# A change to a kernel

A Trainium2 kernel in raw Bass. Each change is traced through the code before it is run; then its result is given, and at the end why.

## The inputs

From the reference program:

~~~python
kernel_name = 'mk_seq_postln_d1_jaxref_r4_e8e2b7'
~~~

The reference program's inputs, by name, type and shape:

~~~text
L0_attn_x: float32 [8, 512, 256]
L0_attn_Wk: float32 [256, 256]
L0_attn_Wq: float32 [256, 256]
L0_attn_Wv: float32 [256, 256]
L0_attn_Wo: float32 [256, 256]
L0_attn_bo: float32 [256]
L0_attn_kln_g: float32 [16]
L0_attn_kln_b: float32 [16]
L0_attn_qln_g: float32 [16]
L0_attn_qln_b: float32 [16]
L0_ffn_router_w: float32 [8, 256]
L0_ffn_router_b: float32 [8]
L0_ffn_temperature: float32 [1]
L0_ffn_wg: float32 [8, 256, 512]
L0_ffn_wp: float32 [8, 256, 512]
L0_ffn_wo: float32 [8, 512, 256]
~~~

## The kernel

This version passes the check below. Parts that the changes do not touch are left out, as marked.

~~~python
from contextlib import ExitStack
import concourse.bass as bass
from concourse import mybir
P = 128
NB, T, EMB = 8, 512, 256
H, D = 16, 16
E, FF, K = 8, 512, 2
TT = T // P
NT = NB * TT
EC = EMB // P
FC = FF // P
HH = H // 2
# ... lines 13 to 17 left out
SLOT_TILES = NB * T * K // P + E
SLOTS = SLOT_TILES * P
HOTS = 8
# ... lines 21 to 24 left out
AX = mybir.AxisListType.X
# ... lines 26 to 29 left out
U32 = mybir.dt.uint32
MAXB = 6
# ... lines 32 to 35 left out
STB = 3
def at_least(engine, semaphore, value):
    if not isinstance(value, int) or value > 0:
        engine.wait_ge(semaphore, value)
# ... lines 40 to 57 left out
        self.engine, self.semaphore, self.count = engine, semaphore, count
# ... lines 59 to 62 left out
def layer(nc, x, Wk, Wq, Wv, Wo, bo, kln_g, kln_b, qln_g, qln_b, router_w, router_b,
# ... lines 64 to 67 left out
    x1_tiles = x1_dram.rearrange("(b t p) e -> b p t e", b=NB, p=P)
    ys_dram = nc.dram_tensor("ys_dram", [NB * T * K + SLOTS, EMB], F32, kind="Internal").ap()
    with ExitStack() as ctx:
        def sb(name, shape, dt=F32, where=ctx):
            return where.enter_context(nc.sbuf_tensor(name, shape, dt))
        def bank(name, shape=(P, 512), dt=F32, where=ctx):
            return where.enter_context(nc.psum_tensor(name, list(shape), dt))
# ... lines 75 to 82 stand in the diff
        ident_b = sb("ident_b", [P, P], BF16)
        ones = sb("ones", [P, P])
        ones_b = sb("ones_b", [P, P], BF16)
        before_b = sb("before_b", [P, P], BF16)
        mask_ij = sb("mask_ij", [P, P], BF16)
        mask_ji = sb("mask_ji", [P, P], BF16)
        eps_col = sb("eps_col", [P, 1])
# ... lines 90 to 123 left out
        headsT = a("headsT", [P, 2, T])
        y_stats = a("y_stats", [P, TT, 6])
        y_mv = a("y_mv", [P, TT, 2])
        yn = [a(f"yn{i}", [P, TT]) for i in range(5)]
        y_rstd = a("y_rstd", [P, TT])
        x1T = headsT
# ... lines 130 to 141 stand in the diff
        col_diag = f("col_diag", [NB * E, NB * E])
        gates = f("gates", [P, NT, E])
        best = f("best", [P, NT, 8])
        best_at = f("best_at", [P, NT, 8], U32)
        best_atf = f("best_atf", [P, NT, K])
        expert_iota = f("expert_iota", [P, E])
        chosen = [f(f"chosen{k}", [P, NT, E]) for k in range(K)]
        chosen_b = f("chosen_b", [P, NT, E], BF16)
        counts = f("counts", [P, NT, E])
        scan = [f(f"scan{i}", [P, NT, E]) for i in range(2)]
        n_tiles_i = f("n_tiles_i", [P, E], I32)
        n_tiles_j = f("n_tiles_j", [P, E], I32)
# ... lines 154 to 159 stand in the diff
        slot_i = f("slot_i", [P, K, NT], I32)
# ... lines 161 to 167 stand in the diff
        unfilled_row = f("unfilled_row", [P, SLOT_TILES])
        unfilled = f("unfilled", [P, SLOT_TILES])
        send_to = f("send_to", [P, SLOT_TILES], U32)
        token_of = f("token_of", [P, SLOT_TILES], U32)
        top_sum = f("top_sum", [P, NT])
        top_gate = f("top_gate", [P, NT, K])
        tile_iota = f("tile_iota", [P, SLOT_TILES])
# ... lines 175 to 200 stand in the diff
        pv_bank = bank("pv_bank", where=psum_a)
        prep_bank = [bank(f"prep_bank{i}", where=psum_a) for i in range(PREPB)]
        out_bank = bank("out_bank", where=psum_a)
        other_bank = st_bank + [pv_bank]
        g_bank, p_bank, h_bank, y_bank = other_bank
        x_bank = prep_bank[0]
# ... lines 207 to 212 left out
        experts_loaded = sem("experts_loaded")
# ... lines 214 to 255 left out
        iotas_ready = sem("iotas_ready")
        x1_loaded = sem("x1_loaded")
        tile_equal = sem("tile_equal")
        tile_coded = sem("tile_coded")
        row_hot_v = sem("row_hot_v")
        row_apart = sem("row_apart")
# ... lines 262 to 265 left out
        x_at_ready = sem("x_at_ready")
        y_at_ready = sem("y_at_ready")
        slots_ready = sem("slots_ready")
        tiles_ready = sem("tiles_ready")
# ... lines 270 to 275 stand in the diff
        hid_ready = sem("hid_ready")
        hid_turned = sem("hid_turned")
        hidT_ready = sem("hidT_ready")
        yo_full = sem("yo_full")
# ... lines 280 to 407 left out
        def note_maxima(b, half, p, some=range(MAXB)):
# ... lines 409 to 441 left out
        def out_done(engine, step, after=1):
            engine.wait_ge(out_taken, step[0] + after)
        def prep_done(engine, step):
            _, k, uses = step
            engine.wait_ge(prep_taken[k], uses + 1)
        def row_hots(engine, i, op):
            some = slice(i * HOTS, (i + 1) * HOTS)
            rows = slot_row[:, :, :].rearrange("p k t -> p (k t)")[:, some]
            return engine.tensor_tensor(row_hot[:, some, :], rows.unsqueeze(2).broadcast_to([P, HOTS, P]),
                                        row_iota[:, :].unsqueeze(1).broadcast_to([P, HOTS, P]), op)
        def scale_shift(engine, s, gained, shifted, u):
            v = normed[:, :, s * P:(s + 1) * P].rearrange("p t (h d) -> p t h d", d=D)
            engine.tensor_tensor(v, v, gains[:, s:s + 1, :].unsqueeze(2).broadcast_to([P, TT, HH, D]),
                                 ALU.mult).then_inc(gained, 1)
            engine.wait_ge(gained, u + 1)
            engine.tensor_tensor(v, v, shifts[:, s:s + 1, :].unsqueeze(2).broadcast_to([P, TT, HH, D]),
                                 ALU.add).then_inc(shifted, 1)
        block = ctx.enter_context(nc.Block())
        @block.sync
        def _(sp):
            for i, w in enumerate((Wq, Wk, Wv, Wo)):
                sp.dma_start(w_rows[:, i, :, :], w.rearrange("(c p) e -> p c e", p=P)).then_inc(inputs_loaded, 16)
            sp.dma_start(x_in[:, :, :], x_tiles[0]).then_inc(x_loaded, 16)
            sp.dma_start(rw_rows[:, :], router_w).then_inc(inputs_loaded, 16)
            rows = ((gains[:, 0, :], qln_g), (gains[:, 1, :], kln_g), (shifts[:, 0, :], qln_b),
                    (shifts[:, 1, :], kln_b), (bo_row[:, :], bo), (rb_row[:, :], router_b))
            for to, row in rows:
                sp.dma_start(to, row.partition_broadcast(P)).then_inc(inputs_loaded, 16)
            sp.dma_start(temp_col[:, :], temperature.partition_broadcast(P)).then_inc(inputs_loaded, 16)
            sp.dma_start(x_res[:, :, :], x_tiles[0]).then_inc(res_loaded, 16)
            def load_x(b):
                sp.wait_ge(prep_full, prep("x", b.after(-1), 0, EC - 1)[0] + 1)
# ... lines 474 to 479 left out
            def save_x1(b):
                sp.wait_ge(x1_ready, TT * (b.at + 1))
                sp.dma_start(x1_tiles[bass.ds(b.at, 1)].rearrange("o p t e -> (o p) t e"), x1).then_inc(
                    x1_saved, 16)
            load_x(Batch(1))
            with sp.Fori(1, NB - 1) as at:
                load_x(Batch(at, 2).after(1))
                load_residual(Batch(at, 2))
                save_x1(Batch(at, 2).after(-1))
            load_residual(Batch(NB - 1))
            save_x1(Batch(NB - 2))
# ... lines 491 to 500 stand in the diff
            for par in range(2):
                sp.wait_ge(yo_sent[par], 16 * (SLOT_TILES // 2))
            y_rows = ys_dram[0:NB * T * K, :].rearrange("(t p k) e -> t p k e", p=P, k=K)
            def load_two(g, half):
                for j in range(4):
                    n = half * 4 + j
                    if g is not None:
                        sp.wait_ge(comb_b, 4 * (g - 2) + j + 1)
# ... lines 509 to 511 left out
            def store(g, half):
                for j in range(4):
                    n = half * 4 + j
                    sp.wait_ge(comb_ready, 4 * g + j + 1)
                    sp.dma_start(out_tiles[bass.ds(4 * g + j, 1)].rearrange("o p e -> (o p) e"),
                                 scaled_z[n][:, :]).then_inc(stored[n], 16)
# ... lines 518 to 525 left out
            for n in range(8):
                sp.wait_ge(stored[n], 16 * (GROUPS // 2))
        @block.gpsimd
        def _(pool):
# ... lines 530 to 537 left out
            pool.affine_select(out=ident[:, :], in_=ident[:, :], compare_op=ALU.not_equal, fill=1.0, base=0,
                               pattern=[[-1, P]], channel_multiplier=1).then_inc(consts_ready, 1)
            pool.affine_select(out=mask_ij[:, :], in_=mask_ij[:, :], compare_op=ALU.is_ge, fill=MASKED, base=0,
                               pattern=[[-1, P]], channel_multiplier=1).then_inc(consts_ready, 1)
            pool.affine_select(out=mask_ji[:, :], in_=mask_ji[:, :], compare_op=ALU.is_ge, fill=MASKED, base=0,
                               pattern=[[1, P]], channel_multiplier=-1).then_inc(consts_ready, 1)
            pool.affine_select(out=before_b[:, :], in_=ones_b[:, :], compare_op=ALU.is_gt, fill=0.0, base=0,
                               pattern=[[1, P]], channel_multiplier=-1).then_inc(consts_ready, 1)
# ... lines 546 to 554 left out
            def project(b, half):
# ... lines 556 to 559 left out
                pool.tensor_tensor(squares[:, :, :], raw[:, :, :], raw[:, :, :], ALU.mult).then_inc(squares_ready, 1)
# ... lines 561 to 565 left out
            def heads_of(b, half, g):
                if half == 1 and g == 0:
                    pool.wait_ge(res_loaded, 16 * (b.at + 1))
                    pool.tensor_tensor(x_res, x_res, bo_row[:, :].unsqueeze(1).broadcast_to([P, TT, EMB]),
                                       ALU.add).then_inc(res_ready, 1)
            pool.wait_ge(w_ready, 3)
# ... lines 572 to 577 stand in the diff
                      allow_small_or_imprecise_dtypes=True).then_inc(iotas_ready, 1)
            pool.iota(row_iota[:, :], [[1, P]], base=0, channel_multiplier=0,
                      allow_small_or_imprecise_dtypes=True).then_inc(iotas_ready, 1)
# ... lines 581 to 592 stand in the diff
                pool.wait_ge(x_at_ready, t + 1)
                pool.sem_inc(send_passed, 1)
                at_least(pool, xg_turned, t - 3)
                pool.sem_inc(send_passed, 1)
                pool.indirect_dma_start(xg[k][:, :], None, x1_dram,
                                        bass.IndirectOffsetOnAxis(x_at[k][:, 0:1], 0)).then_inc(xg_loaded[k], 16)
            def send(t, par, n):
                at_least(pool, yo_sent[par], 16 * n)
                pool.tensor_copy(y_at[par][:, :], send_to[:, bass.ds(t, 1)]).then_inc(y_at_ready, 1)
# ... lines 602 to 605 left out
                pool.indirect_dma_start(ys_dram, bass.IndirectOffsetOnAxis(y_at[par][:, 0:1], 0),
                                        y_out[par][:, :], None).then_inc(yo_sent[par], 16)
# ... lines 608 to 620 left out
        def _(act):
            act.preload_act_table_set("natural_log_exp_and_others")
            def take_x(b):
                for c in range(EC):
                    n, k, _ = prep("x", b, 0, c)
                    act.wait_ge(prep_full, n + 1)
                    act.copy(xT[:, c, :], prep_bank[k][:, :]).then_inc(prep_taken[k], 1)
            def project(b, half):
                u = 2 * b.at + half
                at_least(act, normed_ready, u)
                for i in range(TT // 2):
                    n, k, _ = prep("project", b, half, i)
                    act.wait_ge(prep_full, n + 1)
                    act.copy(raw[:, 2 * i:2 * i + 2, :], prep_bank[k][:, :].rearrange("p (t n) -> p t n", t=2)).then_inc(
                        prep_taken[k], 1)
            def project_v(b, half):
                n, k, _ = prep("v", b, half, 0)
# ... lines 638 to 647 left out
            def split(b, half):
                act.wait_ge(high_ready, 2 * b.at + half + 1)
                act.copy(stack[half][:, :, 0, :, 48:64], stack[half][:, :, 0, :, 0:D].bitcast(F32)).then_inc(
                    again_ready, 1)
                act.copy(stack[half][:, :, 1, :, 16:32], stack[half][:, :, 1, :, 0:D].bitcast(F32)).then_inc(
                    again_ready, 1)
            def turn(b, half, p):
                for kind, to in (("k", kT), ("q", qT)):
                    n, k, _ = prep(kind, b, half, p)
                    act.wait_ge(prep_full, n + 1)
                    act.copy(to[half][:, p, :], prep_bank[k][:, :]).then_inc(prep_taken[k], 1)
            def with_maxima(b, half, p):
                act.wait_ge(out_full, outs("q", b, half, p)[0] + 1)
                act.copy(qT[half][:, p, :], out_bank[:, :]).then_inc(out_taken, 1)
# ... lines 662 to 675 left out
            def more_values(b, half, p, ahead, beside):
                if ahead:
                    weigh(*ahead, LATE)
                if p % 2 == 1:
                    act.wait_ge(pv_done, PAIRS * (2 * b.at + half) + p + 1)
                    act.copy(sumsT[:, :], pv_bank[:, :]).then_inc(sumsT_ready, 1)
            def join(b, half):
                act.wait_ge(out_full, outs("join", b, half, 0)[0] + 1)
                act.copy(headsT[:, half, :], out_bank[:, :]).then_inc(out_taken, 1)
# ... lines 685 to 689 left out
            def turn_x1(b, c):
                act.wait_ge(out_full, outs("x1", b, 1, c)[0] + 1)
                act.copy(x1T[:, c, :], out_bank[:, :]).then_inc(out_taken, 1)
# ... lines 693 to 696 left out
            for i in range(ITERS):
# ... lines 698 to 703 left out
                act.activation(col_exps[:, :], other_bank[0][0:NB * E, :], ACT.Exp, bias=col_nmax[:, :],
                               accum_out=col_sum[:, :]).then_inc(route_a, 1)
                act.wait_ge(route_a, 4 * i + 3)
                act.activation(col_ln[:, :], col_sum[:, :], ACT.Ln).then_inc(route_a, 1)
# ... lines 708 to 713 stand in the diff
                act.activation(row_hot[:, some, :], row_hot[:, some, :], ACT.Square).then_inc(row_apart2, 1)
                act.wait_ge(row_apart2, i + 1)
                act.activation(row_hot[:, some, :], row_hot[:, some, :], ACT.Relu, bias=ones[:, 0:1],
                               scale=-1.0).then_inc(row_hot_a, 1)
            def turned(t, par):
# ... lines 719 to 724 stand in the diff
            def hidden(t, par):
                act.wait_ge(hid_turned, t + 1)
                act.copy(hidT[par][:, :, :], h_bank[:, :].rearrange("p (c n) -> p c n", c=FC)).then_inc(
                    hidT_ready, 1)
# ... lines 729 to 740 left out
            def seed(g, half):
                act.wait_ge(comb_mv, 4 * (g + 1))
                act.activation(zn[half][0][:, :], z_mv[half][:, :, 1], ACT.Ln, bias=eps4_col[:, :]).then_inc(comb_ln, 1)
                act.wait_ge(comb_ln, g + 1)
                act.activation(zn[half][1][:, :], zn[half][0][:, :], ACT.Exp, scale=-0.5).then_inc(comb_seed, 1)
            def scaled(g, half, i):
                act.wait_ge(comb_scale, g + 1)
                for j in range(4):
                    at_least(act, stored[half * 4 + j], 16 * i)
                    act.activation(scaled_z[half * 4 + j][:, :], acc[half * 4 + j][:, :], ACT.Identity,
                                   bias=z_shift[half][:, j:j + 1], scale=z_rstd[half][:, j:j + 1]).then_inc(comb_ready, 1)
# ... lines 752 to 765 left out
        def _(dve):
            def rsqrt_newton(seed, half_v, t2, t3, to, var, scale, chain, count, ready, at, eps=EPS):
                dve.tensor_scalar(half_v, var, -0.5 * scale, -0.5 * eps, ALU.mult, ALU.add).then_inc(chain, 1)
                dve.wait_ge(ready, at)
                dve.wait_ge(chain, count + 1)
                dve.tensor_tensor(t2, half_v, seed, ALU.mult).then_inc(chain, 1)
                dve.wait_ge(chain, count + 2)
                dve.tensor_tensor(t3, t2, seed, ALU.mult).then_inc(chain, 1)
                dve.wait_ge(chain, count + 3)
                dve.scalar_tensor_tensor(out=to, in0=t3, scalar=1.5, in1=seed, op0=ALU.add,
                                         op1=ALU.mult).then_inc(chain, 1)
                dve.wait_ge(chain, count + 4)
            dve.wait_ge(inputs_loaded, 16 * 12)
            dve.tensor_scalar(gains[:, :, :], gains[:, :, :], QK_SCALE, None, ALU.mult).then_inc(w_ready, 1)
            dve.tensor_scalar(shifts[:, :, :], shifts[:, :, :], QK_SCALE, None, ALU.mult).then_inc(w_ready, 1)
# ... lines 781 to 793 left out
            dve.tensor_copy(rwT[:, :, :], out_bank[:, 0:EC * E].rearrange("p (c e) -> p c e", c=EC)).then_inc(
                w_copied, 1)
            dve.wait_ge(w_copied, 9)
            for i in range(2):
                for c in range(EC):
                    dve.tensor_reduce(w_mean[:, i, c, :], w_qkvT[:, c, :, i, :].rearrange(
                        "p h (g d) -> p h g d", d=D), AX, ALU.add).then_inc(w_mean_done, 1)
# ... lines 801 to 837 left out
            def maxima(b, half, p, some=range(MAXB)):
                u = 2 * b.at + half
                h0 = 2 * p
                for i in some:
                    n, k, _ = prep("max", b, half, MAXB * p + i)
# ... lines 843 to 852 left out
                high = stack[half][:, :, 0, h0:h0 + 2, 32]
# ... lines 854 to 863 left out
            def heads_of(b, half, g):
# ... lines 865 to 868 left out
                dve.tensor_tensor(heads[:, :, g * 4 * D:(g + 1) * 4 * D].rearrange("p t (h d) -> p t h d", h=4),
                                  o[:, :, :, 0:D], recip[:, :, :].unsqueeze(3).broadcast_to([P, TT, 4, D]),
                                  ALU.mult).then_inc(out_taken, 1)
            def project_out(b, i):
# ... lines 873 to 875 left out
                dve.tensor_tensor(y[:, 2 * i:2 * i + 2, :], out_bank[:, :].rearrange("p (t e) -> p t e", t=2),
                                  x_res[:, 2 * i:2 * i + 2, :], ALU.add).then_inc(out_taken, 1)
# ... lines 878 to 886 left out
            def norm_x1(b):
# ... lines 888 to 891 left out
                for t in range(TT):
                    dve.tensor_scalar(x1[:, t, :], y[:, t, :], y_mv[:, t, 0:1], y_rstd[:, t:t + 1], ALU.subtract,
                                      ALU.mult).then_inc(x1_ready, 1)
            def route_logits(b):
                dve.wait_ge(out_full, outs("logits", b, 1, 0)[0] + 1)
                dve.tensor_tensor(logits[:, :, bass.ds(b.at, 1), :].rearrange("p t o e -> p (t o) e"),
                                  out_bank[:, 0:TT * E].rearrange("p (t e) -> p t e", e=E),
                                  rb_row[:, :].unsqueeze(1).broadcast_to([P, TT, E]), ALU.add).then_inc(
# ... lines 900 to 905 left out
            dve.tensor_scalar(lg, lg, inv_temp[:, 0:1], None, ALU.mult).then_inc(route_v, 1)
            for i in range(ITERS):
                dve.wait_ge(route_v, routed(i, 0))
                dve.tensor_reduce(row_a[:, :], lg, AX, ALU.max).then_inc(rows_max, 1)
                dve.wait_ge(rows_max, i + 1)
                dve.tensor_tensor(lg, lg, row_a[:, :].unsqueeze(2).broadcast_to([P, NT, E]), ALU.subtract).then_inc(
                    route_v, 1)
                dve.wait_ge(route_a, 4 * i + 1)
                dve.tensor_reduce(row_a[:, :], exps[:, :, :], AX, ALU.add).then_inc(route_v, 1)
                dve.wait_ge(route_a, 4 * i + 2)
                dve.tensor_tensor(lg, lg, row_b[:, :].unsqueeze(2).broadcast_to([P, NT, E]), ALU.subtract).then_inc(
                    route_v, 1)
                dve.wait_ge(route_p, 2 * i + 1)
                dve.tensor_reduce(col_nmax[:, :], other_bank[0][0:NB * E, :], AX, ALU.max, negate=True).then_inc(
                    route_v, 1)
                dve.wait_ge(route_a, 4 * i + 4)
                dve.tensor_tensor(col_lse[:, :], col_ln[:, :], col_nmax[:, :], ALU.subtract).then_inc(route_v, 1)
                dve.wait_ge(route_v, routed(i, 5))
                dve.tensor_scalar(col_diag[:, :], ident[0:NB * E, 0:NB * E], col_lse[:, 0:1], None,
                                  ALU.mult).then_inc(route_v, 1)
# ... lines 926 to 928 left out
                dve.tensor_tensor(logits[:, :, :, :], logits[:, :, :, :], cols, ALU.subtract).then_inc(route_v, 1)
            done = routed(ITERS, 0)
            dve.wait_ge(route_a, 4 * ITERS + 1)
            link = Chain(dve, route_v, done)
            link(dve.tensor_reduce(row_a[:, :], gates[:, :, :], AX, ALU.add))
            link(dve.tensor_scalar(row_a[:, :], row_a[:, :], 1e-8, None, ALU.add))
            link(dve.reciprocal(row_b[:, :], row_a[:, :]))
            link(dve.tensor_tensor(gates[:, :, :], gates[:, :, :], row_b[:, :].unsqueeze(2).broadcast_to([P, NT, E]),
                                   ALU.mult))
            for t in range(NT):
                last = dve.max(best[:, t, :], gates[:, t, :])
            link(last)
            for t in range(NT):
# ... lines 942 to 948 stand in the diff
            dve.tensor_tensor(chosen_b[:, :, :], chosen[0][:, :, :], chosen[1][:, :, :], ALU.add).then_inc(choice_ready, 1)
            dve.wait_ge(route_p, 2 * ITERS + 1)
            link(dve.tensor_copy(counts[:, :, :], other_bank[3][:, 0:NT * E].rearrange("p (t e) -> p t e", e=E)))
            src, step, n = counts, 1, 0
            while step < NT:
                dst = scan[n % 2]
                link(dve.tensor_copy(dst[:, 0:step, :], src[:, 0:step, :]))
# ... lines 956 to 978 left out
            for k in range(K):
                link(dve.tensor_tensor(slot_of[k][:, :, :], slot_all[:, :, :], chosen[k][:, :, :], ALU.mult))
                link(dve.tensor_reduce(slot_f[:, k, :], slot_of[k][:, :, :], AX, ALU.add))
            link(dve.tensor_copy(slot_i[:, :, :], slot_f[:, :, :]))
            link(dve.tensor_scalar(slot_tile_i[:, :, :], slot_i[:, :, :], 7, None, ALU.arith_shift_right))
            link(dve.tensor_copy(slot_tile[:, :, :], slot_tile_i[:, :, :]))
            dve.scalar_tensor_tensor(out=slot_row[:, :, :], in0=slot_tile[:, :, :], scalar=-float(P),
                                     in1=slot_f[:, :, :], op0=ALU.mult, op1=ALU.add).then_inc(slots_ready, 1)
# ... lines 987 to 1006 stand in the diff
            dve.tensor_tensor(send_to[:, :], unfilled[:, :], code_row[:, :], ALU.add).then_inc(lists_ready, 1)
            link(dve.tensor_tensor(top_sum[:, :], best[:, :, 0], best[:, :, 1], ALU.add))
            link(dve.tensor_scalar(top_sum[:, :], top_sum[:, :], 1e-8, None, ALU.add))
            link(dve.reciprocal(top_sum[:, :], top_sum[:, :]))
            link(dve.tensor_scalar(top_sum[:, :], top_sum[:, :], 0.5, None, ALU.mult))
            link(dve.tensor_tensor(top_gate[:, :, :].rearrange("p (b t) k -> p t b k", b=NB),
                                   best[:, :, 0:K].rearrange("p (t b) k -> p t b k", b=NB),
                                   top_sum[:, :].rearrange("p (t b) -> p t b", b=NB).unsqueeze(3).broadcast_to(
                                       [P, TT, NB, K]), ALU.mult))
            def hidden(t, par):
                dve.wait_ge(relu_ready, t + 1)
                dve.wait_ge(p_full, t + 1)
                dve.tensor_tensor(hid[par][:, :], gate_act[par][:, :], p_bank[:, :], ALU.mult).then_inc(hid_ready, 1)
            def result(i, k):
                t, par = 4 * i + k, k % 2
# ... lines 1022 to 1033 stand in the diff
            four_tiles(SLOT_TILES // 4 - 1, True)
            def add_four(i, half):
                g = 2 * i + half
                for j in range(4):
                    n = half * 4 + j
                    dve.wait_ge(yt_loaded[n], 16 * (i + 1))
                    at_least(dve, comb_ready, 4 * (g - 2) + j + 1)
                    dve.scalar_tensor_tensor(out=acc[n][:, :], in0=y_two[n][:, 0, :],
                                             scalar=top_gate[:, bass.ds(4 * g + j, 1), 0],
                                             in1=x1_all[:, bass.ds(4 * g + j, 1), :].rearrange("p o e -> p (o e)"),
                                             op0=ALU.mult, op1=ALU.add).then_inc(comb_a, 1)
                for j in range(4):
                    n = half * 4 + j
                    dve.wait_ge(comb_a, 4 * g + j + 1)
                    dve.scalar_tensor_tensor(out=acc[n][:, :], in0=y_two[n][:, 1, :],
                                             scalar=top_gate[:, bass.ds(4 * g + j, 1), 1], in1=acc[n][:, :],
                                             op0=ALU.mult, op1=ALU.add).then_inc(comb_b, 1)
                for j in range(4):
                    dve.wait_ge(comb_b, 4 * g + j + 1)
                    dve.bn_stats(z_stats[:, j, :], acc[half * 4 + j][:, :]).then_inc(comb_stats, 1)
                dve.wait_ge(comb_stats, 4 * (g + 1))
                dve.sem_inc(wait_passed, 1)
                for j in range(4):
                    dve.bn_aggr(z_mv[half][:, j, :], z_stats[:, j, :]).then_inc(comb_mv, 1)
            def scale_four(g, half):
# ... lines 1059 to 1061 left out
                dve.scalar_tensor_tensor(out=z_shift[half][:, :], in0=z_mv[half][:, :, 0], scalar=-1.0,
                                         in1=z_rstd[half][:, :], op0=ALU.mult, op1=ALU.mult).then_inc(comb_scale, 1)
            dve.wait_ge(x1_loaded, 16 * NB)
# ... lines 1065 to 1074 left out
        def _(pe):
# ... lines 1076 to 1087 left out
            def free_prep(kind, b, half, i):
                _, k, uses = prep(kind, b, half, i)
# ... lines 1090 to 1100 left out
            def take_x(b):
                pe.wait_ge(x_loaded, 16 * (b.at + 1))
                for c in range(EC):
                    to = free_prep("x", b, 0, c)
# ... lines 1105 to 1107 left out
            def project(b, half):
# ... lines 1109 to 1111 left out
                for i in range(TT // 2):
                    to = free_prep("project", b, half, i)
# ... lines 1114 to 1120 left out
            def project_v(b, half):
                to = free_prep("v", b, half, 0)
# ... lines 1123 to 1134 left out
            def row_maxima(b, half, p, i):
                to = free_prep("max", b, half, MAXB * p + i)
# ... lines 1137 to 1155 left out
            def score(b, half, p, i):
# ... lines 1157 to 1159 left out
                to = st_bank[i % STB]
# ... lines 1161 to 1171 left out
            def value(b, half, p, j):
# ... lines 1173 to 1176 left out
                for h in range(2):
                    i, c = PLACE[h, j]
                    rows = slice((2 * p + h) % 4 * VW, ((2 * p + h) % 4 + 1) * VW)
                    last = pe.matmul(pv_bank[rows, j * P:T], v_aug[half][:, j, 2 * p + h, :],
                                     probsT[p % 2][:, i, c:c + (TT - j) * P], start=j == 0, stop=j == TT - 1,
                                     skip_group_check=True)
# ... lines 1183 to 1217 left out
            def heads_of(b, half, g):
                pe.wait_ge(sumsT_ready, 2 * (2 * b.at + half) + g + 1)
                to = free_out("heads", b, half, g)
# ... lines 1221 to 1223 left out
            def join(b, half):
                to = free_out("join", b, half, 0)
# ... lines 1226 to 1228 left out
            def project_out(b, i):
                to = free_out("y", b, 1, i)
# ... lines 1231 to 1236 left out
            def turn_x1(b, c):
                pe.wait_ge(x1_ready, TT * (b.at + 1))
                to = free_out("x1", b, 1, c)
# ... lines 1240 to 1242 left out
            def route_logits(b):
                to = free_out("logits", b, 1, 0)
# ... lines 1245 to 1262 left out
            pe.matmul(other_bank[2][:, 0:NT * E], before_b[:, :], chosen_b[:, :, :].rearrange("p t e -> p (t e)"),
                      start=True, stop=True)
            pe.matmul(other_bank[3][:, 0:NT * E], ones_b[:, :], chosen_b[:, :, :].rearrange("p t e -> p (t e)"),
                      start=True, stop=True).then_inc(route_p, 1)
# ... lines 1267 to 1297 stand in the diff
                pe.wait_ge(hid_ready, t + 1)
                at_least(pe, hidT_ready, t)
                for c in range(FC):
                    last = pe.transpose(h_bank[:, c * P:(c + 1) * P], hid[k % 2][:, c * P:(c + 1) * P], ident[:, :])
# ... lines 1302 to 1312 left out
            def four_tiles(i, last=False):
                for k in range(4):
                    turn_h(i, k)
                    if not (last and k == 3):
                        up(i, k + 1)
                    if not (last and k >= 2):
                        turn_x(i, k + 2)
# ... lines 1320 to 1326 stand in the diff
            four_tiles(0)
            with pe.Fori(1, SLOT_TILES // 4 - 1) as i:
                four_tiles(i)
            four_tiles(SLOT_TILES // 4 - 1, True)
# ... lines 1331 to 1347 left out
~~~

## The check

Each version is built for the chip and then run in the instruction-level simulator with its race detector on. The run must end, and the outputs must be finite and agree with the reference within bounds. A version can fail by a data race, a semaphore race, a deadlock, NaN or inf, wrong values, a read of memory that it has not written, or a refusal by the build. The simulator fills memory that was never written with NaN and refuses most reads of bytes that still belong to an earlier tile.

## Change 1, to the kernel above

~~~diff
--- before.py
+++ after.py
@@ -75,8 +75,7 @@
         def sem(name):
             return ctx.enter_context(nc.semaphore(name))
         experts = sb("experts", [P, 2, E * EC * FF])
-        wg_sb = experts[:, 0, :].rearrange("p (e n) -> p e n", e=E)
-        wp_sb = experts[:, 1, :].rearrange("p (e n) -> p e n", e=E)
+        w_high = experts[:, :, :].rearrange("p s (e n) -> p s e n", e=E).bitcast(F32R)
         flat = experts[:, :, :].rearrange("p a n -> p (a n)")
         w_rows = flat[:, 2 * E * EC * FF - 8 * EMB:].rearrange("p (i c e) -> p i c e", i=4, c=2)
         ident = sb("ident", [P, P])
@@ -130,12 +129,11 @@
         att_mem.close()
         ffn_mem = ExitStack()
         f = lambda name, shape, dt=F32: sb(name, shape, dt, ffn_mem)
+        w_low = f("w_low", [P, 2, E, EC * FF], BF16)
         wo_sb = f("wo_sb", [P, E, FC * EMB])
         row_a = f("row_a", [P, NT])
         row_b = f("row_b", [P, NT])
-        exps = f("exps", [P, NT, E])
         col_nmax = f("col_nmax", [NB * E, 1])
-        col_exps = f("col_exps", [NB * E, T])
         col_sum = f("col_sum", [NB * E, 1])
         col_ln = f("col_ln", [NB * E, 1])
         col_lse = f("col_lse", [NB * E, 1])
@@ -154,6 +152,9 @@
         n_tiles = f("n_tiles", [P, E])
         escan = [f(f"escan{i}", [P, E]) for i in range(2)]
         first_slot = f("first_slot", [P, E])
+        with ExitStack() as sinkhorn_mem:
+            exps = sb("exps", [P, NT, E], where=sinkhorn_mem)
+            col_exps = sb("col_exps", [NB * E, T], where=sinkhorn_mem)
         slot_all = f("slot_all", [P, NT, E])
         slot_of = [f(f"slot_of{k}", [P, NT, E]) for k in range(K)]
         slot_f = f("slot_f", [P, K, NT])
@@ -161,7 +162,8 @@
         slot_tile_i = f("slot_tile_i", [P, K, NT], I32)
         slot_tile = f("slot_tile", [P, K, NT])
         slot_row = f("slot_row", [P, K, NT])
-        code = f("code", [P, K, NT])
+        code_parts = f("code_parts", [P, 2, K, NT])
+        code_sum = f("code_sum", [P, SLOT_TILES])
         row_iota = f("row_iota", [P, P])
         code_row = f("code_row", [P, SLOT_TILES])
         code_row_i = f("code_row_i", [P, SLOT_TILES], I32)
@@ -175,26 +177,30 @@
         past = f("past", [1, SLOT_TILES, E])
         tile_ef = f("tile_ef", [1, SLOT_TILES])
         tile_e = f("tile_e", [1, SLOT_TILES], I32)
+        with ExitStack() as list_mem:
+            row_hot = sb("row_hot", [P, K * NT, P], BF16, where=list_mem)
+            tile_code = sb("tile_code", [P, K * NT, 2, SLOT_TILES], BF16, where=list_mem)
+            tile_hot = [sb(f"tile_hot{i}", [P, HOTS, SLOT_TILES], where=list_mem) for i in range(2)]
+            w_raw = [sb(f"w_raw{i}", [P, 2, EC * FF], where=list_mem) for i in range(2)]
+        x1_all = f("x1_all", [P, NT, EMB])
+        y_two = [flat[:, i * K * EMB:(i + 1) * K * EMB].rearrange("p (k e) -> p k e", k=K) for i in range(8)]
+        acc = [flat[:, (8 * K + i) * EMB:(8 * K + i + 1) * EMB] for i in range(8)]
+        scaled_z = [flat[:, (8 * K + 8 + i) * EMB:(8 * K + 9 + i) * EMB] for i in range(8)]
+        z_stats = f("z_stats", [P, 4, 6])
+        z_mv = [f(f"z_mv{i}", [P, 4, 2]) for i in range(2)]
+        zn = [[f(f"zn{i}_{n}", [P, 4]) for n in range(5)] for i in range(2)]
+        z_rstd = [f(f"z_rstd{i}", [P, 4]) for i in range(2)]
+        z_shift = [f(f"z_shift{i}", [P, 4]) for i in range(2)]
         xg = [f(f"xg{i}", [P, EMB]) for i in range(4)]
-        x_at = [f(f"x_at{i}", [P, 1], U32) for i in range(4)]
-        xgT = [f(f"xgT{i}", [P, EC, P]) for i in range(2)]
+        xgT = [f(f"xgT{i}", [P, EC, P], F32R) for i in range(2)]
+        xgT_low = [f(f"xgT_low{i}", [P, EC, P], F32R) for i in range(2)]
+        xgT_b = [f(f"xgT_b{i}", [P, EC, P], BF16) for i in range(2)]
         gate_act = [f(f"gate_act{i}", [P, FF]) for i in range(2)]
         hid = [f(f"hid{i}", [P, FF]) for i in range(2)]
         hidT = [f(f"hidT{i}", [P, FC, P]) for i in range(2)]
         y_out = [f(f"y_out{i}", [P, EMB]) for i in range(2)]
         y_at = [f(f"y_at{i}", [P, 1], U32) for i in range(2)]
-        with ExitStack() as list_mem:
-            row_hot = sb("row_hot", [P, K * NT, P], where=list_mem)
-            tile_code = sb("tile_code", [P, K * NT, SLOT_TILES], where=list_mem)
-        x1_all = f("x1_all", [P, NT, EMB])
-        y_two = [f(f"y_two{i}", [P, K, EMB]) for i in range(8)]
-        acc = [f(f"acc{i}", [P, EMB]) for i in range(8)]
-        scaled_z = [f(f"scaled_z{i}", [P, EMB]) for i in range(8)]
-        z_stats = f("z_stats", [P, 4, 6])
-        z_mv = [f(f"z_mv{i}", [P, 4, 2]) for i in range(2)]
-        zn = [[f(f"zn{i}_{n}", [P, 4]) for n in range(5)] for i in range(2)]
-        z_rstd = [f(f"z_rstd{i}", [P, 4]) for i in range(2)]
-        z_shift = [f(f"z_shift{i}", [P, 4]) for i in range(2)]
+        x_at = [f(f"x_at{i}", [P, 1], U32) for i in range(4)]
         ffn_mem.close()
         psum_a = ExitStack()
         st_bank = [bank(f"st_bank{i}", where=psum_a) for i in range(STB)]
@@ -270,6 +276,11 @@
         xg_loaded = [sem(f"xg_loaded{i}") for i in range(4)]
         xg_turned = sem("xg_turned")
         xgT_ready = sem("xgT_ready")
+        xgT_b_ready = sem("xgT_b_ready")
+        xgT_low_ready = sem("xgT_low_ready")
+        w_raw_loaded = [sem(f"w_raw_loaded{i}") for i in range(2)]
+        w_high_ready = sem("w_high_ready")
+        w_low_ready = sem("w_low_ready")
         g_full = sem("g_full")
         p_full = sem("p_full")
         relu_ready = sem("relu_ready")
@@ -491,10 +502,14 @@
             save_x1(Batch(NB - 1))
             sp.wait_ge(x1_saved, 16 * NB)
             sp.wait_ge(out_taken, len(out_steps))
-            for to, w, c in ((wg_sb, wg, EC), (wp_sb, wp, EC), (wo_sb, wo, FC)):
-                for e in range(E):
-                    sp.dma_start(to[:, e, :].rearrange("p (c n) -> p c n", c=c),
-                                 w[e].rearrange("(c p) n -> p c n", p=P)).then_inc(experts_loaded, 16)
+            for e in range(E):
+                if e >= 2:
+                    sp.wait_ge(w_low_ready, e - 1)
+                for i, w in enumerate((wg, wp)):
+                    sp.dma_start(w_raw[e % 2][:, i, :].rearrange("p (c n) -> p c n", c=EC),
+                                 w[e].rearrange("(c p) n -> p c n", p=P)).then_inc(w_raw_loaded[e % 2], 16)
+                sp.dma_start(wo_sb[:, e, :].rearrange("p (c n) -> p c n", c=FC),
+                             wo[e].rearrange("(c p) n -> p c n", p=P)).then_inc(experts_loaded, 16)
             sp.wait_ge(lists_ready, 1)
             for b in range(NB):
                 sp.dma_start(x1_all[:, b * TT:(b + 1) * TT, :], x1_tiles[b]).then_inc(x1_loaded, 16)
@@ -572,6 +587,11 @@
             attention(pool, Steps(project=project, norm=norm, heads=heads_of))
             pool.wait_ge(out_taken, len(out_steps))
             pool.wait_ge(x1_saved, 16 * NB)
+            def row_differences():
+                pool.wait_ge(iotas_ready, 8)
+                pool.wait_ge(slots_ready, 1)
+                for i in range(1, K * NT // HOTS, 2):
+                    row_hots(pool, i, ALU.subtract).then_inc(row_apart, 1)
             pool.iota(expert_iota[:, :], [[1, E]], base=0, channel_multiplier=0,
                       allow_small_or_imprecise_dtypes=True).then_inc(iotas_ready, 1)
             pool.iota(tile_iota[:, :], [[1, SLOT_TILES]], base=0, channel_multiplier=0,
@@ -581,12 +601,16 @@
             pool.iota(unfilled_row[:, :], [[P, SLOT_TILES]], base=NB * T * K, channel_multiplier=1,
                       allow_small_or_imprecise_dtypes=True).then_inc(iotas_ready, 1)
             for k in range(K):
-                pool.iota(code[:, k, :], [[K * P, TT], [K * T, NB]], base=k + 1, channel_multiplier=K,
+                pool.iota(code_parts[:, 0, k, :], [[K * P, TT], [K * T, NB]], base=0, channel_multiplier=0,
                           allow_small_or_imprecise_dtypes=True).then_inc(iotas_ready, 1)
-            pool.wait_ge(iotas_ready, 6)
-            pool.wait_ge(slots_ready, 1)
-            for i in range(1, K * NT // HOTS, 2):
-                row_hots(pool, i, ALU.subtract).then_inc(row_apart, 1)
+                pool.iota(code_parts[:, 1, k, :], [[0, NT]], base=k + 1, channel_multiplier=K,
+                          allow_small_or_imprecise_dtypes=True).then_inc(iotas_ready, 1)
+            for e in range(E):
+                if e == E // 2 + 1:
+                    row_differences()
+                pool.wait_ge(w_high_ready, e + 1)
+                pool.tensor_tensor(w_low[:, :, e, :], w_raw[e % 2][:, :, :], w_high[:, :, e, :].bitcast(F32),
+                                   ALU.subtract).then_inc(w_low_ready, 1)
             def gather(t, k, n):
                 at_least(pool, xg_loaded[k], 16 * n)
                 pool.tensor_copy(x_at[k][:, :], token_of[:, bass.ds(t, 1)]).then_inc(x_at_ready, 1)
@@ -708,6 +732,9 @@
             act.wait_ge(route_v, routed(ITERS, 0))
             act.activation(gates[:, :, :], logits[:, :, :, :].rearrange("p t b e -> p (t b) e"),
                            ACT.Exp).then_inc(route_a, 1)
+            for e in range(E):
+                act.wait_ge(w_raw_loaded[e % 2], 32 * (e // 2 + 1))
+                act.copy(w_high[:, :, e, :], w_raw[e % 2][:, :, :]).then_inc(w_high_ready, 1)
             for i in range(K * NT // HOTS // 2):
                 some = slice((2 * i + 1) * HOTS, (2 * i + 2) * HOTS)
                 act.wait_ge(row_apart, i + 1)
@@ -719,6 +746,8 @@
                 act.wait_ge(xg_turned, t + 1)
                 act.copy(xgT[par][:, :, :], x_bank[:, 0:EMB].rearrange("p (c n) -> p c n", c=EC)).then_inc(
                     xgT_ready, 1)
+                act.wait_ge(xgT_ready, t + 1)
+                act.copy(xgT_b[par][:, :, :], xgT[par][:, :, :].bitcast(F32)).then_inc(xgT_b_ready, 1)
             def gate(t, par):
                 act.wait_ge(g_full, t + 1)
                 act.activation(gate_act[par][:, :], g_bank[:, :], ACT.Relu).then_inc(relu_ready, 1)
@@ -942,7 +971,7 @@
                 last = dve.max_index(best_at[:, t, :], best[:, t, :], gates[:, t, :])
             link(last)
             link(dve.tensor_copy(best_atf[:, :, :], best_at[:, :, 0:K]))
-            dve.wait_ge(iotas_ready, 6)
+            dve.wait_ge(iotas_ready, 8)
             for k in range(K):
                 link(dve.tensor_tensor(chosen[k][:, :, :], best_atf[:, :, k:k + 1].broadcast_to([P, NT, E]),
                                        expert_iota[:, :].unsqueeze(1).broadcast_to([P, NT, E]), ALU.is_equal))
@@ -987,20 +1016,23 @@
             dve.wait_ge(slots_ready, 1)
             for i in range(K * NT // HOTS):
                 some = slice(i * HOTS, (i + 1) * HOTS)
-                flat_k = lambda m: m[:, :, :].rearrange("p k t -> p (k t)")[:, some].unsqueeze(2).broadcast_to(
-                    [P, HOTS, SLOT_TILES])
-                dve.tensor_tensor(tile_code[:, some, :], flat_k(slot_tile),
+                def spread(m):
+                    return m.rearrange("p k t -> p (k t)")[:, some].unsqueeze(2).broadcast_to([P, HOTS, SLOT_TILES])
+                hot = tile_hot[i % 2][:, :, :]
+                dve.tensor_tensor(hot, spread(slot_tile[:, :, :]),
                                   tile_iota[:, :].unsqueeze(1).broadcast_to([P, HOTS, SLOT_TILES]),
                                   ALU.is_equal).then_inc(tile_equal, 1)
                 if i % 2 == 0:
                     row_hots(dve, i, ALU.is_equal).then_inc(row_hot_v, 1)
                 dve.wait_ge(tile_equal, i + 1)
-                dve.tensor_tensor(tile_code[:, some, :], tile_code[:, some, :], flat_k(code),
-                                  ALU.mult).then_inc(tile_coded, 1)
+                for part in range(2):
+                    dve.tensor_tensor(tile_code[:, some, part, :], hot, spread(code_parts[:, part, :, :]),
+                                      ALU.mult).then_inc(tile_coded, 1)
             dve.wait_ge(slots_coded, 1)
-            code_of = other_bank[1][:, 0:SLOT_TILES]
-            dve.tensor_scalar(unfilled[:, :], code_of, 0.0, None, ALU.is_le)
-            link(dve.tensor_scalar(code_row[:, :], code_of, -1.0, 0.0, ALU.add, ALU.max))
+            link(dve.tensor_reduce(code_sum[:, :], other_bank[1][:, 0:2 * SLOT_TILES].rearrange(
+                "p (s t) -> p t s", s=2), AX, ALU.add))
+            dve.tensor_scalar(unfilled[:, :], code_sum[:, :], 0.0, None, ALU.is_le)
+            link(dve.tensor_scalar(code_row[:, :], code_sum[:, :], -1.0, 0.0, ALU.add, ALU.max))
             dve.tensor_copy(code_row_i[:, :], code_row[:, :])
             link(dve.tensor_tensor(unfilled[:, :], unfilled[:, :], unfilled_row[:, :], ALU.mult))
             link(dve.tensor_scalar(token_of[:, :].bitcast(I32), code_row_i[:, :], 1, None, ALU.arith_shift_right))
@@ -1022,12 +1054,20 @@
                 dve.wait_ge(yo_full, t + 1)
                 at_least(dve, yo_sent[par], 16 * (2 * i + k // 2))
                 dve.tensor_copy(y_out[par][:, :], y_bank[:, 0:EMB]).then_inc(yo_ready, 1)
+            def low_tokens(t, par):
+                dve.wait_ge(xgT_ready, t + 1)
+                dve.tensor_tensor(xgT_low[par][:, :, :], x_bank[:, 0:EMB].rearrange("p (c n) -> p c n", c=EC),
+                                  xgT[par][:, :, :].bitcast(F32), ALU.subtract).then_inc(xgT_low_ready, 1)
             def four_tiles(i, last=False):
                 for k in range(4):
                     if not (last and k == 3):
                         hidden(4 * i + k + 1, (k + 1) % 2)
+                    if not (last and k >= 2):
+                        low_tokens(4 * i + k + 2, k % 2)
                     result(i, k)
+            low_tokens(0, 0)
             hidden(0, 0)
+            low_tokens(1, 1)
             four_tiles(0)
             with dve.Fori(1, SLOT_TILES // 4 - 1) as i:
                 four_tiles(i)
@@ -1267,31 +1307,40 @@
             for n in range(K * NT):
                 i = n // HOTS
                 if n % HOTS == 0:
-                    pe.wait_ge(tile_coded, i + 1)
+                    pe.wait_ge(tile_coded, 2 * (i + 1))
                     if i % 2 == 0:
                         pe.wait_ge(row_hot_v, i // 2 + 1)
                     else:
                         pe.wait_ge(row_hot_a, i // 2 + 1)
-                last = pe.matmul(other_bank[1][:, 0:SLOT_TILES], row_hot[:, n, :], tile_code[:, n, :], start=n == 0,
+                last = pe.matmul(other_bank[1][:, 0:2 * SLOT_TILES], row_hot[:, n, :],
+                                 tile_code[:, n, :, :].rearrange("p s t -> p (s t)"), start=n == 0,
                                  stop=n == K * NT - 1)
             last.then_inc(slots_coded, 1)
             def turn_x(i, k):
                 t = 4 * i + k
                 pe.wait_ge(xg_loaded[k % 4], 16 * (i + k // 4 + 1))
-                at_least(pe, xgT_ready, t)
+                at_least(pe, xgT_b_ready, t)
+                at_least(pe, xgT_low_ready, t)
                 for c in range(EC):
                     last = pe.transpose(x_bank[:, c * P:(c + 1) * P], xg[k % 4][:, c * P:(c + 1) * P], ident[:, :])
                 last.then_inc(xg_turned, 1)
             def up(i, k):
                 t = 4 * i + k
                 e = pe.value_load(tile_e[0:1, bass.ds(t, 1)], min_val=0, max_val=E - 1)
-                pe.wait_ge(xgT_ready, t + 1)
+                pe.wait_ge(xgT_b_ready, t + 1)
+                pe.wait_ge(xgT_low_ready, t + 1)
                 at_least(pe, hid_ready, t)
-                for w, to, full in ((wg_sb, g_bank, g_full), (wp_sb, p_bank, p_full)):
+                for n, (to, full) in enumerate(((g_bank, g_full), (p_bank, p_full))):
                     for c in range(EC):
-                        last = pe.matmul(to[:, :], xgT[k % 2][:, c, :],
-                                         w[:, bass.ds(e, 1), c * FF:(c + 1) * FF].rearrange("p o n -> p (o n)"),
-                                         start=c == 0, stop=c == EC - 1)
+                        of_c = slice(c * FF, (c + 1) * FF)
+                        high = w_high[:, n, bass.ds(e, 1), of_c].rearrange("p o n -> p (o n)")
+                        low = w_low[:, n, bass.ds(e, 1), of_c].rearrange("p o n -> p (o n)")
+                        pe.matmul(to[:, :], xgT[k % 2][:, c, :], high, start=c == 0, stop=False,
+                                  skip_group_check=True)
+                        pe.matmul(to[:, :], xgT_low[k % 2][:, c, :], high, start=False, stop=False,
+                                  skip_group_check=True)
+                        last = pe.matmul(to[:, :], xgT_b[k % 2][:, c, :], low, start=False, stop=c == EC - 1,
+                                         skip_group_check=True)
                     last.then_inc(full, 1)
             def turn_h(i, k):
                 t = 4 * i + k
@@ -1320,7 +1369,8 @@
                     down(i, k)
             pe.wait_ge(tiles_ready, 1)
             pe.wait_ge(lists_ready, 1)
-            pe.wait_ge(experts_loaded, 16 * 3 * E)
+            pe.wait_ge(experts_loaded, 16 * E)
+            pe.wait_ge(w_low_ready, E)
             turn_x(0, 0)
             up(0, 0)
             turn_x(0, 1)
~~~

### Trace

1. The hunks, in order.
- `wg_sb`, `wp_sb` give way to `w_high`, an F32R view of all of `experts`.
- `w_low` (bf16) is added; `exps`, `col_exps` move into a scope that closes before `slot_all`.
- `code` becomes `code_parts` and `code_sum`.
- `list_mem` now holds bf16 `row_hot`, `tile_code`, plus `tile_hot`, `w_raw`. It is followed by `x1_all`, the z buffers, `xg`, `xgT`, `xgT_low`, `xgT_b` and the rest. `y_two`, `acc`, `scaled_z` become views of `flat`.
- Six new semaphore names.
- SP loads `wg`, `wp` through `w_raw[e % 2]`.
- Pool: 8 iotas, `row_differences`, and the `w_low` subtraction.
- ACT: `w_high` copies and the `xgT_b` copy.
- DVE: `tile_hot`, two code parts, `code_sum`, `low_tokens`.
- PE: new waits, a 144-column list matmul, three matmuls per chunk.

2. Sizes. NT = 32, SLOT_TILES = 8·512·2/128 + 8 = 72, K·NT/HOTS = 8 trips. Per partition: `w_low` 32768 B, `wo_sb` 32768 B. In `list_mem`: `row_hot` 16384, `tile_code` 64·2·72·2 = 18432, `tile_hot` 2·2304, `w_raw` 2·8192, in total 55808 B. After it: `x1_all` 32768, z buffers about 380, `xg` 4096, `xgT` 2048, `xgT_low` 2048, `xgT_b` 1024, `gate_act` 4096, `hid` 4096, `hidT` 4096, `y_out` 2048, about 56.7 KB. The persistent tensors of lines 90 to 123 are left out, so the full total cannot be formed.

3. Code values in bf16. Part 0 is 256·t + 1024·b, that is 256·m with m ≤ 31, which bf16 holds exactly. Part 1 is k + 1 + 2p ≤ 256, also exact. Their sum equals the old `code`. The matmul writes 144 fp32 columns, inside one bank, and `code_sum` reads PSUM as a single input. The arithmetic is unchanged.

4. `iotas_ready`: four single iotas plus 2·2 gives 8, matching both waits. `tile_coded` rises by 2 per trip, and PE waits 2(i+1): 2 on the first trip, 16 on the last. `experts_loaded` receives 8·16 = 128, and PE waits `16 * E`.

5. The `w_raw` ring. Each slot gets two DMAs per expert on its own semaphore. ACT waits 32, 32, 64, 64 … 128. SP at e = 2 waits `w_low_ready` ≥ 1, which means Pool has read `w_raw[0]`; Pool had waited `w_high_ready` ≥ 1, so ACT's read is finished too. At e = 7 the wait is for 6, the end of expert 5 on slot 1. No third DMA can be in flight on a slot when 32 is reached, so each wait has one meaning.

6. Can the ring deadlock with `row_differences` at e = 5? Pool needs `slots_ready`, which depends on DVE, PE and the gates Exp, issued by ACT before its copies. ACT's copy for e = 7 needs SP's load 7, which needs `w_low_ready` ≥ 6, which Pool gives after `row_differences`. ACT then serves `row_apart`, already raised. The chain ends at `slots_ready`, and no printed wait feeds the weights back into it.

7. Aliasing of `w_raw`. It starts 39424 B into the `list_mem` area and ends at 55808, so it lies over the later `xgT` … `hidT`, and clear of `x1_all` (0 to 32768) and `xg` (about 33.2 to 37.2 KB). PE waits `w_low_ready` ≥ 8 before `turn_x(0, 0)`, and ACT's and DVE's writes of those buffers follow `xg_turned`. `xg` lies over `tile_hot` and the tail of `tile_code`; the gathers need `token_of`, and their first wait is in left-out lines. `x1_all` loads wait `lists_ready`, which follows `slots_coded`.

8. `exps` and `col_exps` (3 KB) now lie under `slot_all`, `slot_of`. DVE writes those after `dve.wait_ge(route_a, 4 * ITERS + 1)`, which follows every ACT use. DVE's own reduce of `exps` incremented `route_v`, which ACT waited on before the gates Exp. Ordered.

9. `y_two`, `acc`, `scaled_z` occupy `flat` up to 32·256 = 8192 elements, half of `experts`. SP loads `y_two` after `yo_sent[par]` reaches 16·36, when all 72 tiles have left, so every `up` matmul has read `w_high`. `acc` follows `yt_loaded`.

10. `x_bank`. ACT reads it for `xgT` and increments `xgT_ready`; DVE's `low_tokens` waits `xgT_ready` ≥ t+1 before reading, so the two engines never share the bank. `turn_x` for t waits `xgT_low_ready` ≥ t. For reuse of `xgT_low[par]` at t+2: DVE has passed `p_full` ≥ t+2 in `hidden(t+1)`. `xgT_b[par]` follows `xg_turned` ≥ t+3, raised by a transpose after `up(t)`; the Trainium skill page "PSUM — Partial Sum Buffer" states that matmuls complete in program order. DVE issues `low_tokens` for 0, 1, then 2 … 71, 72 in all, matching PE.

11. `tile_hot` reuse on DVE. Trip 0 writes `tile_hot[0]`, waits `tile_equal` ≥ 1, then two multiplies read it and increment `tile_coded`. Trip 1 writes `tile_hot[1]`, waits `tile_equal` ≥ 2, and multiplies. Trip 2 writes `tile_hot[0]` again. Is that write ordered after trip 0's two reads? DVE's only waits in the loop are `dve.wait_ge(tile_equal, i + 1)`. The wait for 2 in trip 1 is met by trip 1's `is_equal`, issued after trip 0's multiplies on the same engine. No DVE wait names `tile_coded`. The skill page "PSUM — Partial Sum Buffer" gives the VectorE queue as strict FIFO, so the observed completion is that of a later DVE instruction. The skill page "VectorE: DVE Perf Modes" measures staleness only for read-after-write with no instruction between. Here the hazard is write-after-read, with a waited instruction and two more multiplies in between. The wait of trip i+1 is what separates reuse at i+2, through trips 6 and 7, and the double buffer exists to place it there. The order rests on in-order completion within DVE; the Trainium skill does not say this outright.

12. Operand legality. `w_high` is written by ACT as F32R, `xgT_low` by DVE as F32R, so no DMA casts. One PSUM group mixes F32R and bf16 matmuls, `start` only on the first of each bank. F32R output covers 128 partitions and 512 columns. Pool touches only SBUF. Numerically high·high + low·high + high_bf16·low drops only second-order terms. `xgT_low` is written on every tile before PE reads it.

13. Weighing. No counter mismatch, cycle or unwritten read appears in the printed lines. The riskiest new access is the rewrite of `tile_hot[i % 2]`, closed by `dve.wait_ge(tile_equal, i + 1)` of the trip between, provided completion on DVE counts in order; a race report there is the first alternative. SBUF space and the F32R operands come second. The forecast is that the version passes.

Verdict before the run: it passes the check (chance of passing: 62 in 100).

### Result

The version passed the check.

## Why change 1 passed

A near version failed with a data race:

~~~text
PsumBankConflict: PSUM bank conflict (core 0): DVE READ(prep_bank0) and the earlier Activation READ(prep_bank0) both use PSUM bank 4, partitions 0-31, and nothing orders them: the earlier instruction is Activation instruction #815 and engine DVE is only synchronized with Activation instructions through #814.
Prior Instruction I-1689 : ACT TensorCopy out=[dt.bfloat16@xgT_b0_set:[[256, 128], [1, 256]]] in=[dt.float32@prep_bank0_set:[[512, 128], [1, 256]]]  update:S[xgT_b_ready]++1
[cut]
~~~

From that version to this one:

~~~diff
--- before.py
+++ after.py
@@ -745,7 +745,8 @@
             def turned(t, par):
                 act.wait_ge(xg_turned, t + 1)
-                x = x_bank[:, 0:EMB].rearrange("p (c n) -> p c n", c=EC)
-                act.copy(xgT[par][:, :, :], x).then_inc(xgT_ready, 1)
-                act.copy(xgT_b[par][:, :, :], x).then_inc(xgT_b_ready, 1)
+                act.copy(xgT[par][:, :, :], x_bank[:, 0:EMB].rearrange("p (c n) -> p c n", c=EC)).then_inc(
+                    xgT_ready, 1)
+                act.wait_ge(xgT_ready, t + 1)
+                act.copy(xgT_b[par][:, :, :], xgT[par][:, :, :].bitcast(F32)).then_inc(xgT_b_ready, 1)
             def gate(t, par):
                 act.wait_ge(g_full, t + 1)
~~~

The tightest place is `x_bank`, which is `prep_bank[0]`. The change gives it a second reading engine: DVE's `low_tokens` reads it after ACT's copy into `xgT`. The rule comes from the Trainium skill page "PSUM — Partial Sum Buffer": two engines on one bank × quadrant at once collide, reads against reads included. The message applies the same rule.

DVE's only wait in `low_tokens` is `dve.wait_ge(xgT_ready, t + 1)`, so every ACT read of the bank for tile t must lie at or before the instruction that raises `xgT_ready`. In the near version a second ACT read followed it, `act.copy(xgT_b[par][:, :, :], x)`, raising only `xgT_b_ready`. That is I-1689, out `xgT_b0_set`, in `prep_bank0_set`: Activation instruction #815, while DVE was synchronized only through #814, likely the `xgT` copy. The DVE reader is cut from the message and is likely `low_tokens`.

This version fills `xgT_b` from `xgT[par][:, :, :].bitcast(F32)` in SBUF, which leaves ACT one read of `x_bank` per tile, the one DVE waits for. `act.wait_ge(xgT_ready, t + 1)` orders ACT's read of the `xgT` it has just written. PE's next transpose into the bank waits for `xgT_low_ready` ≥ t, which follows both readers. Behaviour on the chip: not run.

The trace in hindsight. Step 10 decided it: DVE waits on `xgT_ready` before reading `x_bank`. It left unsaid that this holds only because the `xgT_b` copy reads SBUF, and it never checked `act.wait_ge(xgT_ready, t + 1)`. Step 13 ranked `tile_hot` as riskiest; the near run shows the bank as a place that did break.

Step 9's "half of `experts`" holds: `experts` has 2·8·2·512 = 16384 elements per partition, so 8192 is half. Step 7 is incomplete in saying that `w_raw` lies over `xgT` … `hidT`: `xgT` lies over `tile_hot[1]` too, and `w_raw` runs on into `y_out`. The slip is harmless, since the writes of `xgT` and `y_out` follow PE's waits for `w_low_ready` ≥ 8 and for `lists_ready` ≥ 1, which DVE raises after its reads of `tile_hot`.

Steps 2 and 7 rested on left-out lines, step 11 on in-order DVE completion. The pass settles, for build and simulator only, SBUF space, F32R operands and `tile_hot` reuse.

To carry over. When a change adds a second engine reading a PSUM bank, list every read of that bank by the first engine and check that the second engine's wait covers the last of them, since two reads of one bank × quadrant also conflict.
